# A change to a kernel

A Trainium2 kernel in raw Bass. Each change is traced through the code before it is run; then its result is given, and at the end why.

## The inputs

The reference program's inputs, by name, type and shape:

~~~text
L0_attn_x: float32 [1, 4096, 256]
L0_attn_in_proj_w: float32 [256, 512]
L0_attn_in_proj_b: float32 [512]
L0_attn_conv_w: float32 [256, 1, 3]
L0_attn_conv_b: float32 [256]
L0_attn_logit_a: float32 [256]
L0_attn_ssm_b: float32 [256]
L0_attn_ssm_c: float32 [256]
L0_attn_ssm_d: float32 [256]
L0_attn_out_proj_w: float32 [256, 256]
L0_attn_out_proj_b: float32 [256]
L0_attn_ln_w: float32 [256]
L0_attn_ln_b: float32 [256]
L0_ffn_W1: float32 [256, 1024]
L0_ffn_b1: float32 [1024]
L0_ffn_W2: float32 [1024, 256]
L0_ffn_b2: float32 [256]
L1_attn_w_qkv: float32 [768, 256]
L1_attn_w_out: float32 [256, 256]
L1_attn_b_out: float32 [256]
L1_ffn_slot_query: float32 [1, 16, 256]
L1_ffn_d_Wq: float32 [256, 256]
L1_ffn_d_Wk: float32 [256, 256]
L1_ffn_d_Wv: float32 [256, 256]
L1_ffn_d_Wo: float32 [256, 256]
L1_ffn_d_bq: float32 [256]
L1_ffn_d_bk: float32 [256]
L1_ffn_d_bv: float32 [256]
L1_ffn_d_bo: float32 [256]
L1_ffn_c_Wq: float32 [256, 256]
L1_ffn_c_Wk: float32 [256, 256]
L1_ffn_c_Wv: float32 [256, 256]
L1_ffn_c_Wo: float32 [256, 256]
L1_ffn_c_bq: float32 [256]
L1_ffn_c_bk: float32 [256]
L1_ffn_c_bv: float32 [256]
L1_ffn_c_bo: float32 [256]
L1_ffn_e_ln_g: float32 [16, 256]
L1_ffn_e_ln_b: float32 [16, 256]
L1_ffn_e_W1: float32 [16, 256, 1024]
L1_ffn_e_b1: float32 [16, 1024]
L1_ffn_e_Wg: float32 [16, 256, 1024]
L1_ffn_e_bg: float32 [16, 1024]
L1_ffn_e_W2: float32 [16, 1024, 256]
L1_ffn_e_b2: float32 [16, 256]
~~~

## The kernel

This version passes the check below. Parts that the changes do not touch are left out, as marked.

~~~python
import numpy as np
import concourse.bass as bass
from concourse import mybir
from contextlib import ExitStack
f32 = mybir.dt.float32
bf16 = mybir.dt.bfloat16
ALU = mybir.AluOpType
ACT = mybir.ActivationFunctionType
AX = mybir.AxisListType
ds = bass.ds
P = 128
T = 4096
D = 256
KD = D // P
TILES = T // P
CH = 512
NCH = T // CH
TPC = CH // P
F = 1024
KF = F // P
H = 16
HD = D // H
E = 16
PAIRS = H * E
EPS = 1e-5
SCALE = HD ** -0.5
# ... lines 27 to 45 left out
STATS = 5
class Steps:
    def __init__(self, engine, sem, base=0):
        self.engine, self.sem, self.at = engine, sem, base
    def add(self, instruction):
        instruction.then_inc(self.sem, 1)
        self.at = self.at + 1
    def wait(self):
        self.engine.wait_ge(self.sem, self.at)
# ... lines 55 to 57 left out
        self.at = self.at + 1
# ... lines 59 to 77 left out
def build(nc, A, out, stop=99):
    with ExitStack() as ctx:
        program(nc, A, out, ctx, stop)
def program(nc, A, out, ctx, stop):
    taken = set()
    def sb(name, shape, dt=f32, stack=ctx):
        name += "_again" * (name in taken)
        taken.add(name)
        return stack.enter_context(nc.sbuf_tensor(name, shape, dt))
    sems = {}
    def sem(name):
        if name not in sems:
            sems[name] = ctx.enter_context(nc.semaphore(name))
        return sems[name]
    X = sb("X", [P, TILES, D])
    mv = sb("mv", [P, TILES, 2])
    st6 = sb("st6", [P, TPC, 6])
    mv4 = sb("mv4", [P, TPC, 2])
    sd = sb("sd", [P, TILES])
    rstd = sb("rstd", [P, TILES])
    eps = sb("eps", [P, 1])
    ident = sb("ident", [P, P])
    identb = sb("identb", [P, P], bf16)
# ... lines 101 to 113 left out
    ps = ctx.enter_context(nc.psum_tensor("ps", [P, 8, CH], f32))
    front = [0, 0]
    def norm_tiles(dst, chunk, src=None, m=None, r=None):
        src, m, r = src or X, m or mv, r or rstd
        for t in range(TPC):
            k = chunk * TPC + t
            last = nc.vector.tensor_scalar(dst[:, t:t + 1, :], src[:, ds(k, 1), :], m[:, ds(k, 1), 0:1],
                                           r[:, ds(k, 1)], ALU.subtract, ALU.mult)
        return last
# ... lines 123 to 127 left out
    def stats(dve, steps, chunk, src=None, m=None):
        src, m = src or X, m or mv
        steps.wait_alone()
        for t in range(TPC):
            i = nc.vector.bn_stats(st6[:, t, :], src[:, ds(chunk * TPC + t, 1), :])
        steps.add(i)
        steps.wait_alone()
        for t in range(TPC):
            i = nc.vector.bn_aggr(mv4[:, t, :], st6[:, t, :])
        steps.add(i)
        steps.wait()
        steps.add(nc.vector.tensor_scalar(m[:, ds(chunk * TPC, TPC), :], mv4[:, :, :], 1.0, None, ALU.mult))
    def root(m=None):
        nc.scalar.activation(sd[:, :], (m or mv)[:, :, 1], ACT.Sqrt, bias=eps[:, :]).then_inc(sem("sd_ready"), 1)
    def reciprocal_of_root(dve, nth, dst=None):
# ... lines 143 to 166 stand in the diff
                             (W["lnw"], A["ln_w"].partition_broadcast(P)), (W["lnb"], A["ln_b"].partition_broadcast(P)),
                             (mask, A["c_mask"]), (slotsel, A["c_slot"]), (pick, A["c_pick"]), (cols, A["cols"]),
                             (rows16, A["rows16"]), (eb, A["eb"]), (bo_half, A["c_bo"].partition_broadcast(P)),
                             ]
                    later += [(dW[n], A[n].rearrange("(k p) f -> p k f", p=P)) for n in SLOT_W]
                    for dst, src in later:
                        sp.dma_start(dst[...], src).then_inc(sem("later_loaded"), 16)
                    sp.wait_ge(sem("later_loaded"), 16 * len(later))
# ... lines 175 to 186 stand in the diff
                            act.wait_ge(sem("down_done"), b8 + n + 1)
# ... lines 188 to 200 stand in the diff
                    pe.wait_ge(sem("nT_ready"), base + n)
                    transposes(nbuf[:, par]).then_inc(sem("transposed"), 1)
                def chunk(n, par):
                    pe.wait_ge(sem("nT_ready"), base + n + 1)
                    for f in range(KF):
                        pe.wait_ge(sem("relu_done"), (b8 + n) * KF + f + 1)
                        for k in range(KD):
                            i = nc.tensor.matmul(ps[:, 2 + f % 4, :], w1[:, k, f * P:(f + 1) * P], nT[:, par, k, :],
                                                 start=(k == 0), stop=(k == KD - 1))
                        i.then_inc(sem("up_done"), 1)
                    turn(n + 1, 1 - par)
                    pe.wait_ge(sem("relu_done"), (b8 + n + 1) * KF + 4)
                    pe.wait_ge(sem("x_updated"), b8 + n)
                    for t in range(TPC):
                        for f in range(KF):
                            i = nc.tensor.matmul(ps[:, 6 + t // 2, (t % 2) * D:(t % 2 + 1) * D],
                                                 hT[:, f, t * P:(t + 1) * P], w2[:, f, :],
# ... lines 218 to 255 stand in the diff
                    nc.vector.scalar_tensor_tensor(xc, ps[:, 6:8, :].rearrange("p b (t d) -> p (b t) d", d=D),
                                                   0.5, xc, ALU.mult, ALU.add).then_inc(sem("x_updated"), 1)
# ... lines 258 to 264 stand in the diff
    def scan_layer(W):
# ... lines 266 to 327 stand in the diff
                            for k in range(KD):
                                i = nc.tensor.matmul(ps[:, 2 + c, :], win[:, k, c * P:(c + 1) * P], nT[:, par, k, :],
# ... lines 330 to 446 stand in the diff
        with ExitStack() as s3:
            ring = sb("ring", [P, RING, 4 * F], stack=s3)
            nbuf = sb("s_nbuf", [P, 2, TPC, D], stack=s3)
            nT = sb("s_nT", [P, 2, KD, CH], stack=s3)
            zs = sb("zs", [P, KD, PAIRS], stack=s3)
            rsum = sb("rsum", [P, 2], stack=s3)
            pool_pairs(inst, n8, first, ring, nbuf, nT, zs, rsum)
            xq = sb("xq", [P, KD, PAIRS], stack=s3)
# ... lines 455 to 472 left out
    def pool_pairs(inst, n8, first, ring, nbuf, nT, zs, rsum):
        ring_of[0] = ring
        base, nbase = front
        front[0] += NCH + 1
        front[1] += 2 * NCH + 3
        with ExitStack() as s4:
# ... lines 479 to 488 left out
            with nc.Block() as block:
                @block.sync
                def _(sp):
                    unit_loads(sp, inst, range(RING))
                @block.scalar
                def _(act):
# ... lines 495 to 499 left out
                    def chunk(n, par):
                        turned(n + 1, 1 - par)
                        act.wait_ge(sem("pool_scored"), n8 + n + 1)
                        nc.scalar.activation(scores[:, :, ds(n * CH, CH)], ps[:, 2 + 2 * par:4 + 2 * par, :],
                                             ACT.Copy).then_inc(sem("scores_saved"), 1)
# ... lines 505 to 508 left out
                    def weigh(n, par):
                        act.wait_ge(sem("prob_turned"), inst * (NCH + 1) + n)
                        for c in range(2):
                            i = nc.scalar.activation(prob[:, par, c, :], scores[:, c, ds((n % NCH) * CH, CH)], ACT.Exp,
                                                     bias=nb[:, c:c + 1], scale=SCALE, accum_out=sums[:, c, ds(n % NCH, 1)])
# ... lines 514 to 520 left out
                def _(pe):
# ... lines 522 to 542 left out
                    def turn(n, par):
                        pe.wait_ge(sem("normed"), nbase + n + 1)
                        pe.wait_ge(sem("nT_ready"), base + n)
                        transposes(nbuf[:, par]).then_inc(sem("transposed"), 1)
# ... lines 547 to 566 left out
                    def pool(n, par):
                        pe.wait_ge(sem("probT_ready"), inst * (NCH + 1) + n + 1)
                        pe.wait_ge(sem("normed"), nbase + NCH + 2 + n + 1)
# ... lines 570 to 586 left out
                def _(dve):
                    s = Steps(dve, sem("pool_start"), inst * 5)
                    if first:
                        f = Steps(dve, sem("fold_step"))
# ... lines 591 to 594 left out
                            f.add(nc.vector.tensor_scalar(sqT[:, k, :], ps[:, 6, k * E:(k + 1) * E], cols[:, 0, k:k + 1], None, ALU.add))
                        f.wait()
                        for k in range(KD):
                            i = nc.vector.tensor_tensor(qb[:, k, :].rearrange("p (h s) -> p h s", h=H),
                                                        sqT[:, k, None, :].to_broadcast([P, H, E]),
                                                        mask[:, k, :, None].to_broadcast([P, H, E]), ALU.mult)
                        i.then_inc(sem("fold_dve"), 1)
                        dve.wait_ge(sem("fold_pe"), 3)
# ... lines 603 to 609 stand in the diff
                        dve.wait_ge(sem("transposed"), base + n + 1)
                        norm_tiles(nbuf[:, par], (n + 2) % NCH).then_inc(sem("normed"), 1)
                        dve.wait_ge(sem("scores_saved"), n8 + n + 1)
                        nc.vector.tensor_reduce(mx8[:, :, ds(n, 1)], scores[:, :, ds(n * CH, CH)], AX.X, ALU.max).then_inc(sem("chunk_max"), 1)
                    with dve.Fori(0, NCH // 2) as i:
                        chunk(2 * i, 0)
                        chunk(2 * i + 1, 1)
                    dve.wait_ge(sem("chunk_max"), n8 + NCH)
                    s.add(nc.vector.tensor_reduce(mx[:, :], mx8[:, :, :], AX.X, ALU.max))
                    s.wait()
                    s.add(nc.vector.tensor_tensor(mx[:, :], mx[:, :], pool_c[:, :], ALU.add))
                    s.wait()
                    s.add(nc.vector.tensor_tensor(nb[:, :], pool_c[:, :], mx[:, :], ALU.subtract))
                    s.wait()
                    nc.vector.tensor_scalar(nb[:, :], nb[:, :], SCALE, None, ALU.mult).then_inc(sem("shift_ready"), 1)
                    dve.wait_ge(sem("transposed"), base + NCH + 1)
                    norm_tiles(nbuf[:, 0], 0).then_inc(sem("normed"), 1)
# ... lines 627 to 629 left out
                    def pool(n, par):
                        dve.wait_ge(sem("pooled"), n8 + n)
                        norm_tiles(nbuf[:, 1 - par], (n + 1) % NCH).then_inc(sem("normed"), 1)
# ... lines 633 to 639 left out
                    s.wait()
# ... lines 641 to 643 left out
    def experts(inst, ring, zs, rsum, xq, xb, xm):
        W = dW
        with ExitStack() as s5:
# ... lines 647 to 653 left out
            hT = sb("e_hT", [P, KD, 32], stack=s5)
# ... lines 655 to 659 left out
            oT = sb("e_oT", [P, KD, E], stack=s5)
# ... lines 661 to 663 left out
            with nc.Block() as block:
                @block.sync
                def _(sp):
                    unit_loads(sp, inst, range(RING, UNITS))
                    sp.wait_ge(sem("y_rows"), inst + 1)
                    sp.dma_start(y16[:, :], ys[0:P:32, :].rearrange("j (g d) -> j g d", g=GROUPS)).then_inc(sem("y_loaded"), 16)
                @block.scalar
                def _(act):
# ... lines 672 to 837 left out
        base, nbase = front
# ... lines 839 to 858 left out
                    def _(sp):
                        ov = out.rearrange("a (n p) d -> (a p) n d", p=P)
                        for n in range(NCH):
                            sp.wait_ge(sem("xx_updated"), n8 + n + 1)
                            sp.dma_start(ov[:, n * TPC:(n + 1) * TPC, :], X[:, n * TPC:(n + 1) * TPC, :]).then_inc(sem("stored"), 16)
                        sp.wait_ge(sem("stored"), 16 * NCH)
                @block.gpsimd
                def _(pool):
                    pool.wait_ge(sem("bo_step"), 1)
                    with pool.Fori(0, NCH) as n:
                        pool.wait_ge(sem("normed"), nbase + n + 1)
                        xc = X[:, ds(n * TPC, TPC), :]
                        nc.gpsimd.tensor_tensor(xc, xc, bo_half[:, None, :].to_broadcast([P, TPC, D]), ALU.add).then_inc(sem("xbias_added"), 1)
# ... lines 872 to 880 left out
                    def step(n, par, tail):
                        if not (tail and n == NCH - 1):
                            weigh(n + 1, 1 - par)
                        act.wait_ge(sem("pr_turned"), n8 + n + 1)
                        act.wait_ge(sem("x_out"), n8 + n)
                        nc.scalar.activation(prT[:, :, :, :], ps[:, 4:6, :], ACT.Copy).then_inc(sem("prT_ready"), 1)
                        if not tail:
                            turned(n + 3, 1 - par)
# ... lines 889 to 895 left out
                    def turn(n, par):
                        pe.wait_ge(sem("normed"), nbase + n + 1)
                        pe.wait_ge(sem("nT_ready"), base + n)
                        transposes(nbuf[:, par]).then_inc(sem("transposed"), 1)
# ... lines 900 to 939 left out
                    def norm(n, par):
                        norm_tiles(nbuf[:, par], n % NCH).then_inc(sem("normed"), 1)
# ... lines 942 to 983 left out
    def attention():
        with ExitStack() as s7:
            wout = sb("wout", [P, KD, D], stack=s7)
            bout = sb("bout", [P, D], stack=s7)
            V = sb("V", [P, KT, D], stack=s7)
            parts = nc.dram_tensor("qk_parts", (2, SPLITS, D, T), bf16, kind="Internal").ap()
# ... lines 990 to 993 left out
    def project(wout, bout, V, parts):
        base, nbase = front
        front[0] += NCH + 1
        front[1] += NCH + 1
        with ExitStack() as s8:
# ... lines 999 to 1006 left out
            with nc.Block() as block:
# ... lines 1008 to 1013 left out
                    def chunk(n, par):
                        sp.wait_ge(sem("rotated"), (n - 1) * ITEMS) if not isinstance(n, int) or n > 1 else None
                        sp.dma_start(rope[:, par, :, :], A["c_rope"][:, :, ds(n * CH, CH)]).then_inc(sem(f"rope_loaded{par}"), 16)
# ... lines 1017 to 1033 left out
                def _(act):
# ... lines 1035 to 1056 left out
                def _(pe):
                    def turn(n, par):
                        pe.wait_ge(sem("normed"), nbase + n + 1)
                        pe.wait_ge(sem("nT_ready"), base + n)
                        transposes(nbuf[:, par]).then_inc(sem("transposed"), 1)
                    def chunk(n, par):
                        turn(n + 1, 1 - par)
                        pe.wait_ge(sem("nT_ready"), base + n + 1)
# ... lines 1065 to 1071 left out
                        for m in range(ITEMS):
                            pe.wait_ge(sem("banks_read"), n * ITEMS + m + 1)
                            for b in range(2):
                                at = 3 * D * b + m * P
# ... lines 1076 to 1085 left out
                def _(pool):
                    pool.sem_inc(sem("split_done"), ITEMS)
                    with pool.Fori(0, NCH) as n:
                        for m in range(ITEMS + 1):
                            if m < ITEMS:
                                pool.wait_ge(sem("first_done"), n * ITEMS + m + 1)
                                nc.gpsimd.tensor_tensor(tb[:, m, :], ta[:, m, :], part[:, m, 0, :], ALU.subtract).then_inc(sem("rest_done"), 1)
                            if m:
                                pool.wait_ge(sem("middle_done"), n * ITEMS + m)
                                nc.gpsimd.tensor_tensor(part[:, m - 1, 2, :], tb[:, m - 1, :], part[:, m - 1, 1, :], ALU.subtract).then_inc(sem("split_done"), 1)
# ... lines 1096 to 1102 stand in the diff
                        steps.at = n * ITEMS
                        dve.wait_ge(sem("transposed"), base + n)
                        norm_tiles(nbuf[:, 1 - par], (n + 1) % NCH).then_inc(sem("normed"), 1)
                        dve.wait_ge(sem(f"rope_loaded{par}"), 16 * (n // 2) + 16)
                        for m in range(ITEMS):
                            b = m % 2
                            scale = SCALE if m < 2 else 1.0
                            dve.wait_ge(sem("qk_done"), n * ITEMS + m + 1)
                            dve.wait_ge(sem("split_done"), n * ITEMS + m + 1)
                            steps.add(nc.vector.scalar_tensor_tensor(ta[:, m, :], ps[:, 2 + 2 * b, :], scale, rope[:, par, 0, :], ALU.mult, ALU.mult))
                            nc.vector.scalar_tensor_tensor(tb[:, m, :], ps[:, 3 + 2 * b, :], scale, rope[:, par, 1, :],
                                                           ALU.mult, ALU.mult).then_inc(sem("banks_read"), 1)
                            steps.wait()
# ... lines 1116 to 1120 left out
    def attend(V, O, parts):
        SC, AV, MB = 0, 4, 5
        SLOT0 = MAXES + 2 + AHEAD
        QL = 2 * TERMS * 16
        with ExitStack() as s9:
# ... lines 1126 to 1141 left out
            with nc.Block() as block:
                @block.sync
                def _(sp):
                    def load(h, b):
                        for r in range(TERMS):
                            at = slice(r * HD, (r + 1) * HD)
# ... lines 1148 to 1339 left out
    def project_out(wout, bout, O):
        base, nbase = front
        front[0] += NCH + 1
        front[1] += NCH + 2
        with ExitStack() as s10:
            nbuf = sb("o_nbuf", [P, 2, TPC, D], stack=s10)
            nT = sb("o_nT", [P, 2, KD, CH], stack=s10)
            Oh = O[:, 1:ROUNDS + 1, :, :, :].rearrange("p (h a) t j d -> p a h t j d", a=2)
            with nc.Block() as block:
                @block.gpsimd
                def _(pool):
                    with pool.Fori(0, NCH) as n:
                        xc = X[:, ds(n * TPC, TPC), :]
                        nc.gpsimd.tensor_tensor(xc, xc, bout[:, None, :].to_broadcast([P, TPC, D]), ALU.add).then_inc(sem("bout_added"), 1)
                @block.scalar
                def _(act):
                    def turned(n, par):
                        act.wait_ge(sem("transposed"), base + n + 1)
                        nc.scalar.activation(nT[:, par, :, :], ps[:, 0:2, :], ACT.Copy).then_inc(sem("nT_ready"), 1)
                    turned(0, 0)
                    with act.Fori(0, NCH // 2) as i:
                        turned(2 * i + 1, 1)
                        turned(2 * i + 2, 0)
                @block.tensor
                def _(pe):
                    def turn(n, par):
                        pe.wait_ge(sem("normed"), nbase + n + 1)
                        pe.wait_ge(sem("nT_ready"), base + n)
                        transposes(nbuf[:, par]).then_inc(sem("transposed"), 1)
# ... lines 1369 to 1382 left out
                def _(dve):
                    steps = Steps(dve, sem("out_step"))
                    PER = STATS
                    def gather(n, par):
# ... lines 1387 to 1389 left out
                        i.then_inc(sem("normed"), 1)
                    def chunk(n, par):
                        steps.at = n * PER
                        dve.wait_ge(sem("transposed"), base + n + 1)
# ... lines 1394 to 1396 left out
                        xc = X[:, ds(n * TPC, TPC), :]
                        nc.vector.tensor_tensor(xc, xc, ps[:, 6:8, :].rearrange("p b (t d) -> p (b t) d", d=D), ALU.add).then_inc(sem("wout_added"), 1)
                        dve.wait_ge(sem("wout_added"), n + 1)
                        stats(dve, steps, n)
                    gather(0, 0)
                    gather(1, 1)
                    with dve.Fori(0, NCH // 2) as i:
                        chunk(2 * i, 0)
                        chunk(2 * i + 1, 1)
    with ExitStack() as s1:
        W = {"w1": sb("w1", [P, KD, F], stack=s1), "w2": sb("w2", [P, KF, D], stack=s1), "b1": sb("b1", [P, KF], stack=s1),
             "b2h": sb("b2h", [P, D], stack=s1), "win": sb("win", [P, KD, 2 * D], stack=s1),
# ... lines 1409 to 1421 stand in the diff
        attention()
    if stop > 5:
        slots(1)
    if stop < 6:
        with nc.Block() as block:
            @block.sync
            def _(sp):
                sp.dma_start(out.rearrange("a (n p) d -> (a p) n d", p=P), X[:, :, :]).then_inc(sem("stored"), 16)
                sp.wait_ge(sem("stored"), 16)
def layout(i):
    g = {k: np.asarray(v) for k, v in i.items()}
    col = lambda v: np.ascontiguousarray(v.reshape(-1, P).T)
# ... lines 1434 to 1459 left out
def kernel(**inputs):
# ... lines 1461 to 1464 left out
    A = {n: nc.dram_tensor("in_" + n, a.shape, mybir.dt.from_np(a.dtype), kind="ExternalInput").ap() for n, a in arrays.items()}
# ... lines 1466 to 1469 left out
~~~

## The check

Each version is built for the chip and then run in the instruction-level simulator with its race detector on. The run must end, and the outputs must be finite and agree with the reference within bounds. A version can fail by a data race, a semaphore race, a deadlock, NaN or inf, wrong values, a read of memory that it has not written, or a refusal by the build. The simulator fills memory that was never written with NaN and refuses most reads of bytes that still belong to an earlier tile.

## Change 1, to the kernel above

~~~diff
--- before.py
+++ after.py
@@ -143,24 +143,28 @@
         dve.wait_ge(sem("sd_ready"), nth)
         nc.vector.reciprocal((dst or rstd)[:, :], sd[:, :]).then_inc(sem("rstd_ready"), 1)
         dve.wait_ge(sem("rstd_ready"), nth)
-    def ffn(inst, W, x_sems):
-        (base, nbase), b8 = front, inst * NCH
+    def ffn(inst, W):
+        (base, nbase), b8, b10 = front, inst * NCH, inst * (NCH + 2)
         front[0] += NCH + 1
         front[1] += NCH + 1
         w1, w2, b1, b2h, nbuf, nT, hT = (W[k] for k in ("w1", "w2", "b1", "b2h", "nbuf", "nT", "hT"))
+        Hb, mvH, rH, lnw, lnb = (W[k] for k in ("Hb", "mvH", "rH", "lnw", "lnb"))
         with nc.Block() as block:
             if inst == 0:
                 @block.sync
                 def _(sp):
                     xv = A["x"].rearrange("a (n p) d -> (a p) n d", p=P)
-                    for n in range(NCH):
-                        sp.dma_start(X[:, n * TPC:(n + 1) * TPC, :], xv[:, n * TPC:(n + 1) * TPC, :]).then_inc(x_sems[n], 16)
-                        if n == 0:
-                            sp.dma_start(w1[:, :, :], A["W1"].rearrange("(k p) f -> p k f", p=P)).then_inc(sem("w_loaded"), 16)
-                            sp.dma_start(w2[:, :, :], A["W2"].rearrange("(k p) f -> p k f", p=P)).then_inc(sem("w_loaded"), 16)
-                            sp.dma_start(ident[:, :], A["c_ident"]).then_inc(sem("w_loaded"), 16)
-                            sp.dma_start(b1[:, :], A["b1"]).then_inc(sem("w_loaded"), 16)
-                            sp.dma_start(b2h[:, :], A["b2"].partition_broadcast(P)).then_inc(sem("w_loaded"), 16)
+                    def load_x(n):
+                        sp.dma_start(X[:, n * TPC:(n + 1) * TPC, :], xv[:, n * TPC:(n + 1) * TPC, :]).then_inc(sem(f"x_loaded{n}"), 16)
+                    load_x(0)
+                    sp.dma_start(ident[:, :], A["c_ident"]).then_inc(sem("ident_loaded"), 16)
+                    sp.dma_start(w1[:, :, :], A["W1"].rearrange("(k p) f -> p k f", p=P)).then_inc(sem("w1_loaded"), 16)
+                    load_x(1)
+                    sp.dma_start(b1[:, :], A["b1"]).then_inc(sem("b_loaded"), 16)
+                    sp.dma_start(b2h[:, :], A["b2"].partition_broadcast(P)).then_inc(sem("b_loaded"), 16)
+                    sp.dma_start(w2[:, :, :], A["W2"].rearrange("(k p) f -> p k f", p=P)).then_inc(sem("w2_loaded"), 16)
+                    for n in range(2, NCH):
+                        load_x(n)
                     later = [(W["win"], A["in_proj_w"].rearrange("(k p) f -> p k f", p=P)),
                              (W["wo"], A["out_proj_w"].rearrange("(k p) f -> p k f", p=P)),
                              (W["c0"], A["ssm_cols"]), (W["ob"], A["out_proj_b"].partition_broadcast(P)),
@@ -175,12 +179,19 @@
             @block.scalar
             def _(act):
                 if inst == 0:
-                    act.wait_ge(sem("stats0"), NCH)
-                root()
-                act.wait_ge(sem("w_loaded"), 80)
-                act.preload_act_table(ACT.Relu)
+                    act.wait_ge(sem("const_ready"), 1)
+                    act.sem_inc(sem("relu_done"), 4)
+                else:
+                    root(mvH)
+                def root_of(n):
+                    act.wait_ge(sem("chunk_stats"), b10 + n + 1)
+                    c = (n % NCH) * TPC
+                    nc.scalar.activation(sd[:, ds(c, TPC)], mv[:, ds(c, TPC), 1], ACT.Sqrt, bias=eps[:, :]).then_inc(sem("root_done"), 1)
+                act.preload_act_table(ACT.Sqrt)
+                root_of(0)
+                root_of(1)
                 if inst == 0:
-                    act.sem_inc(sem("relu_done"), 4)
+                    act.wait_ge(sem("b_loaded"), 32)
                 def chunk(n, par):
                     for f in range(KF):
                         if f == 0:
@@ -188,13 +199,14 @@
                         act.wait_ge(sem("up_done"), (b8 + n) * KF + f + 1)
                         nc.scalar.activation(hT[:, f, :], ps[:, 2 + f % 4, :], ACT.Relu,
                                              bias=b1[:, f:f + 1]).then_inc(sem("relu_done"), 1)
+                    root_of(n + 2)
                 with act.Fori(0, NCH // 2) as i:
                     chunk(2 * i, 0)
                     chunk(2 * i + 1, 1)
             @block.tensor
             def _(pe):
                 if inst == 0:
-                    pe.wait_ge(sem("w_loaded"), 80)
+                    pe.wait_ge(sem("ident_loaded"), 16)
                     pe.sem_inc(sem("down_done"), 1)
                 def turn(n, par):
                     pe.wait_ge(sem("normed"), nbase + n + 1)
@@ -218,38 +230,79 @@
                                                  start=(f == 0), stop=(f == KF - 1))
                     i.then_inc(sem("down_done"), 1)
                 turn(0, 0)
+                if inst == 0:
+                    pe.wait_ge(sem("w1_loaded"), 16)
+                    pe.wait_ge(sem("w2_loaded"), 16)
                 with pe.Fori(0, NCH // 2) as i:
                     chunk(2 * i, 0)
                     chunk(2 * i + 1, 1)
+            if inst == 1:
+                @block.gpsimd
+                def _(pool):
+                    pool.wait_ge(sem("rstd_ready"), 2)
+                    with pool.Fori(0, NCH) as n:
+                        hc = Hb[:, ds(n * TPC, TPC), :]
+                        xc = X[:, ds(n * TPC, TPC), :]
+                        steps = Steps(pool, sem("fin_step"), 3 * n)
+                        for t in range(TPC):
+                            k = n * TPC + t
+                            i = nc.gpsimd.tensor_scalar(Hb[:, ds(k, 1), :], Hb[:, ds(k, 1), :], mvH[:, ds(k, 1), 0:1],
+                                                        rH[:, ds(k, 1)], ALU.subtract, ALU.mult)
+                        steps.add(i)
+                        steps.wait()
+                        steps.add(nc.gpsimd.tensor_tensor(hc, hc, lnw[:, None, :].to_broadcast([P, TPC, D]), ALU.mult))
+                        steps.wait()
+                        steps.add(nc.gpsimd.tensor_tensor(hc, hc, lnb[:, None, :].to_broadcast([P, TPC, D]), ALU.add))
+                        steps.wait()
+                        nc.gpsimd.tensor_tensor(xc, xc, hc, ALU.add).then_inc(sem("fin_done"), 1)
+                    pool.sem_inc(sem("fin_done"), 2)
             @block.vector
             def _(dve):
+                def recip(n):
+                    dve.wait_ge(sem("root_done"), b10 + n + 1)
+                    c = (n % NCH) * TPC
+                    nc.vector.reciprocal(rstd[:, ds(c, TPC)], sd[:, ds(c, TPC)]).then_inc(sem("rstd_chunk"), 1)
                 if inst == 0:
                     s = Steps(dve, sem("dve_start"))
                     s.add(nc.vector.memset(eps[:, :], EPS))
                     s.add(nc.vector.memset(ones[:, :], 1.0))
                     s.add(nc.vector.memset(zeros[:, :], 0.0))
-                    for n in range(NCH):
-                        dve.wait_ge(x_sems[n], 16)
+                    s.wait()
+                    dve.sem_inc(sem("const_ready"), 1)
+                    for n in range(2):
+                        dve.wait_ge(sem(f"x_loaded{n}"), 16)
                         stats(dve, s, n)
                         s.wait()
-                        dve.sem_inc(sem("stats0"), 1)
-                    dve.wait_ge(sem("w_loaded"), 80)
-                    s.add(nc.vector.tensor_scalar(b2h[:, :], b2h[:, :], 0.5, None, ALU.mult))
-                    s.add(nc.vector.tensor_copy(identb[:, :], ident[:, :]))
-                    s.wait()
-                reciprocal_of_root(dve, 1 + 3 * inst)
-                PER = 1 + STATS
-                steps = Steps(dve, sem("ffn_dve"), b8 * PER)
+                        dve.sem_inc(sem("chunk_stats"), 1)
+                else:
+                    s = Steps(dve, sem("fin_start"))
+                    reciprocal_of_root(dve, 2, rH)
+                    for n in range(2):
+                        dve.wait_ge(sem("fin_done"), n + 1)
+                        stats(dve, s, n)
+                        s.wait()
+                        dve.sem_inc(sem("chunk_stats"), 1)
+                recip(0)
+                dve.wait_ge(sem("rstd_chunk"), b10 + 1)
+                PER = 1 + STATS * (1 + inst)
+                steps = Steps(dve, sem(f"ffn_dve{inst}"))
                 norm_tiles(nbuf[:, 0], 0).then_inc(sem("normed"), 1)
+                recip(1)
                 def turned(n, par):
                     dve.wait_ge(sem("transposed"), base + n + 1)
                     nc.vector.tensor_copy(nT[:, par, :, :], ps[:, 0:2, :]).then_inc(sem("nT_ready"), 1)
                 def chunk(n, par):
-                    steps.at = (n + b8) * PER
+                    steps.at = n * PER
+                    dve.wait_ge(sem("rstd_chunk"), b10 + n + 2)
                     dve.wait_ge(sem("transposed"), base + n)
                     norm_tiles(nbuf[:, 1 - par], (n + 1) % NCH).then_inc(sem("normed"), 1)
                     dve.wait_ge(sem("up_done"), (b8 + n) * KF)
                     turned(n + 1, 1 - par)
+                    if inst:
+                        dve.wait_ge(sem("fin_done"), n + 3)
+                        stats(dve, steps, (n + 2) % NCH)
+                    steps.wait()
+                    dve.sem_inc(sem("chunk_stats"), 1)
                     dve.wait_ge(sem("down_done"), b8 + n + 2)
                     xc = X[:, ds(n * TPC, TPC), :]
                     steps.wait()
@@ -258,7 +311,16 @@
                     dve.wait_ge(sem("x_updated"), b8 + n + 1)
                     steps.add(nc.vector.tensor_tensor(xc, xc, b2h[:, None, :].to_broadcast([P, TPC, D]), ALU.add))
                     stats(dve, steps, n)
+                    recip(n + 2)
                 turned(0, 0)
+                if inst == 0:
+                    for n in range(2, NCH):
+                        dve.wait_ge(sem(f"x_loaded{n}"), 16)
+                        stats(dve, s, n)
+                    dve.wait_ge(sem("b_loaded"), 32)
+                    s.add(nc.vector.tensor_scalar(b2h[:, :], b2h[:, :], 0.5, None, ALU.mult))
+                    s.add(nc.vector.tensor_copy(identb[:, :], ident[:, :]))
+                    s.wait()
                 with dve.Fori(0, NCH // 2) as i:
                     chunk(2 * i, 0)
                     chunk(2 * i + 1, 1)
@@ -266,62 +328,62 @@
         base, nbase = front
         front[0] += NCH + 1
         front[1] += NCH + 2
-        nbuf, nT, win, wo, c0, ob, lnw, lnb = (W[k] for k in ("nbuf", "nT", "win", "wo", "c0", "ob", "lnw", "lnb"))
+        nbuf, nT, win, wo, c0, ob = (W[k] for k in ("nbuf", "nT", "win", "wo", "c0", "ob"))
+        uT, Hb, mvH = (W[k] for k in ("uT", "Hb", "mvH"))
         BU, BV, W0, W1, W2, CB, LOGIT, SB, SC, SD = range(10)
         with ExitStack() as s2:
-            uT = sb("uT", [P, NCH + 1, KD, CH], stack=s2)
             vT = sb("vT", [P, KD, T + 2], stack=s2)
-            Hb = uT[:, 0:NCH, :, :].rearrange("p n k c -> p (n k c)").rearrange("p (n d) -> p n d", d=D)
-            mvH = sb("mvH", [P, TILES, 2], stack=s2)
-            rH = sb("rH", [P, TILES], stack=s2)
             decay = sb("decay", [P, KD], stack=s2)
             decays = sb("decays", [P, KD, CH], stack=s2)
-            t1 = sb("t1", [P, CH], stack=s2)
-            vl = W["hT"][:, 0:2, :]
-            bv = W["hT"][:, 2:4, :]
-            dv = W["hT"][:, 4:6, :]
-            hs = W["hT"][:, 6:8, :]
-            hl = sb("hl", [P, KD], stack=s2)
-            y = hs
-            oT = sb("oT", [P, 2, KD, CH], stack=s2)
-            rn = sb("rn", [P, TPC, D], stack=s2)
+            t1 = sb("t1", [P, 2, KD, CH], stack=s2)
+            hs = sb("hs", [P, 2, KD, CH], stack=s2)
+            bv, dv = ([W["hT"][:, 4 * par + 2 * m:4 * par + 2 * m + 2, :] for par in range(2)] for m in range(2))
+            oT = t1
+            rn = nbuf
             col = lambda j, k: c0[:, j, k:k + 1]
+            cols_of = lambda n: vT[:, :, ds(n * CH, CH)]
             with nc.Block() as block:
                 @block.scalar
                 def _(act):
                     root()
                     nc.scalar.activation(decay[:, :], c0[:, LOGIT, :], ACT.Sigmoid).then_inc(sem("decay_ready"), 1)
                     act.preload_act_table(ACT.Silu)
-                    def project(n):
-                        for k in range(KD):
-                            act.wait_ge(sem("uv_done"), 2 * n + 1)
-                            nc.scalar.activation(uT[:, ds(n, 1), k, :], ps[:, 2 + k:3 + k, :], ACT.Identity, bias=col(BU, k))
-                        for k in range(KD):
-                            act.wait_ge(sem("uv_done"), 2 * n + 2)
-                            i = nc.scalar.activation(vT[:, k, ds((n % NCH) * CH + 1, CH)], ps[:, 4 + k, :], ACT.Silu, bias=col(BV, k))
-                        i.then_inc(sem("uv_saved"), 1)
                     def turned(n, par):
                         act.wait_ge(sem("transposed"), base + n + 1)
                         nc.scalar.activation(nT[:, par, :, :], ps[:, 0:2, :], ACT.Copy).then_inc(sem("nT_ready"), 1)
                     def chunk(n, par):
                         turned(n + 1, 1 - par)
-                        project(n + 1)
-                        act.wait_ge(sem("y_ready"), n + 1)
-                        nc.scalar.activation(y[:, :, :], y[:, :, :], ACT.Silu).then_inc(sem("gate_ready"), 1)
+                        for k in range(KD):
+                            act.wait_ge(sem("uv_done"), 2 * n + 1)
+                            nc.scalar.activation(uT[:, ds(n, 1), k, :], ps[:, 2 + k:3 + k, :], ACT.Identity, bias=col(BU, k))
+                        for k in range(KD):
+                            act.wait_ge(sem("uv_done"), 2 * n + 2)
+                            i = nc.scalar.activation(vT[:, k, ds(n * CH + 1, CH)], ps[:, 4 + k, :], ACT.Silu, bias=col(BV, k))
+                        i.then_inc(sem("uv_saved"), 1)
+                        act.wait_ge(sem("uv_saved"), n + 1)
+                        act.wait_ge(sem("conv_done"), n)
+                        for k in range(KD):
+                            i = nc.scalar.activation(t1[:, par, k, :], vT[:, k, ds(n * CH, CH)], ACT.Identity,
+                                                     bias=col(CB, k), scale=col(W0, k))
+                        i.then_inc(sem("t1_ready"), 1)
                     turned(0, 0)
-                    project(0)
                     with act.Fori(0, NCH // 2) as i:
                         chunk(2 * i, 0)
                         chunk(2 * i + 1, 1)
-                    act.wait_ge(sem("h_saved"), NCH)
-                    root(mvH)
+                    act.sem_inc(sem("uv_saved"), 1)
+                    with act.Fori(0, NCH) as n:
+                        act.wait_ge(sem("y_done"), n + 2)
+                        nc.scalar.activation(cols_of(n), cols_of(n), ACT.Silu).then_inc(sem("gate_ready"), 1)
+                    act.sem_inc(sem("gate_ready"), 1)
                 @block.tensor
                 def _(pe):
+                    pe.wait_ge(sem("later_loaded"), 32)
                     def turn(n, par):
                         pe.wait_ge(sem("normed"), nbase + n + 1)
                         pe.wait_ge(sem("nT_ready"), base + n)
                         transposes(nbuf[:, par]).then_inc(sem("transposed"), 1)
                     def project(n, par):
+                        turn(n + 1, 1 - par)
                         pe.wait_ge(sem("nT_ready"), base + n + 1)
                         pe.wait_ge(sem("uv_saved"), n)
                         for c in range(2 * KD):
@@ -330,117 +392,132 @@
                                                      start=(k == 0), stop=(k == KD - 1))
                             if c % KD == KD - 1:
                                 i.then_inc(sem("uv_done"), 1)
-                    def chunk(n, par):
-                        turn(n + 1, 1 - par)
-                        project(n + 1, 1 - par)
+                    def output(n, par):
                         pe.wait_ge(sem("gated"), n + 1)
                         pe.wait_ge(sem("h_saved"), n)
                         for t in range(TPC):
                             for k in range(KD):
-                                i = nc.tensor.matmul(ps[:, 6 + t // 2, (t % 2) * D:(t % 2 + 1) * D],
+                                i = nc.tensor.matmul(ps[:, 6 - 2 * par + t // 2, (t % 2) * D:(t % 2 + 1) * D],
                                                      oT[:, par, k, t * P:(t + 1) * P], wo[:, k, :],
                                                      start=(k == 0), stop=(k == KD - 1))
                         i.then_inc(sem("wo_done"), 1)
                     turn(0, 0)
-                    project(0, 0)
                     with pe.Fori(0, NCH // 2) as i:
-                        chunk(2 * i, 0)
-                        chunk(2 * i + 1, 1)
+                        project(2 * i, 0)
+                        project(2 * i + 1, 1)
+                    with pe.Fori(0, NCH // 2) as i:
+                        output(2 * i, 0)
+                        output(2 * i + 1, 1)
                 @block.gpsimd
                 def _(pool):
-                    def chunk(n, par):
-                        for k in range(KD):
-                            pool.wait_ge(sem("conv_done"), 2 * n + k + 1)
-                            pool.sem_inc(sem("conv_seen"), 1)
-                            nc.gpsimd.tensor_scalar(bv[:, k, :], vl[:, k, :], col(SB, k), None, ALU.mult)
-                            nc.gpsimd.tensor_scalar(dv[:, k, :], vl[:, k, :], col(SD, k), None, ALU.mult).then_inc(sem("bd_ready"), 1)
+                    def terms(n, par):
+                        pool.wait_ge(sem("y_done"), n)
+                        pool.wait_ge(sem("conv_done"), n + 2)
+                        pool.sem_inc(sem("conv_seen"), 1)
+                        for k in range(KD):
+                            v = vT[:, k, ds(n * CH, CH)]
+                            nc.gpsimd.tensor_scalar(bv[par][:, k, :], v, col(SB, k), None, ALU.mult)
+                            i = nc.gpsimd.tensor_scalar(dv[par][:, k, :], v, col(SD, k), None, ALU.mult)
+                        i.then_inc(sem("bd_ready"), 1)
+                    def residual(n, par):
+                        pool.wait_ge(sem("h_saved"), n)
+                        pool.sem_inc(sem("rn_seen"), 1)
+                        for t in range(TPC):
+                            k = n * TPC + t
+                            i = nc.gpsimd.tensor_scalar(rn[:, par, t:t + 1, :], X[:, ds(k, 1), :], mv[:, ds(k, 1), 0:1],
+                                                        rstd[:, ds(k, 1)], ALU.subtract, ALU.mult)
+                        i.then_inc(sem("rn_ready"), 1)
                         pool.wait_ge(sem("rn_ready"), n + 1)
-                        nc.gpsimd.tensor_tensor(rn[:, :, :], rn[:, :, :], ob[:, None, :].to_broadcast([P, TPC, D]),
+                        nc.gpsimd.tensor_tensor(rn[:, par, :, :], rn[:, par, :, :], ob[:, None, :].to_broadcast([P, TPC, D]),
                                                 ALU.add).then_inc(sem("rnb_ready"), 1)
                     with pool.Fori(0, NCH // 2) as i:
-                        chunk(2 * i, 0)
-                        chunk(2 * i + 1, 1)
-                    pool.wait_ge(sem("h_saved"), NCH)
-                    with pool.Fori(0, NCH) as n:
-                        xc = X[:, ds(n * TPC, TPC), :]
-                        nc.gpsimd.tensor_tensor(xc, xc, lnb[:, None, :].to_broadcast([P, TPC, D]), ALU.add).then_inc(sem("xb_ready"), 1)
+                        terms(2 * i, 0)
+                        terms(2 * i + 1, 1)
+                    pool.wait_ge(sem("transposed"), base + NCH + 1)
+                    with pool.Fori(0, NCH // 2) as i:
+                        residual(2 * i, 0)
+                        residual(2 * i + 1, 1)
                 @block.vector
                 def _(dve):
                     s = Steps(dve, sem("scan_start"))
-                    s.add(nc.vector.memset(hl[:, :], 0.0))
+                    s.add(nc.vector.memset(hs[:, 1, :, CH - 1:CH], 0.0))
                     s.add(nc.vector.memset(vT[:, :, 0:1], 0.0))
                     s.add(nc.vector.memset(vT[:, :, T + 1:T + 2], 0.0))
                     s.add(nc.vector.memset(decays[:, :, :], 1.0))
                     s.wait()
+                    dve.sem_inc(sem("conv_done"), 1)
+                    dve.sem_inc(sem("y_done"), 1)
+                    dve.sem_inc(sem("h_saved"), 1)
                     dve.wait_ge(sem("decay_ready"), 1)
                     for k in range(KD):
                         s.add(nc.vector.tensor_scalar(decays[:, k, :], decays[:, k, :], decay[:, k:k + 1], None, ALU.mult))
                     s.wait()
-                    reciprocal_of_root(dve, 2)
-                    norm_tiles(nbuf[:, 0], 0).then_inc(sem("normed"), 1)
-                    norm_tiles(nbuf[:, 1], 1).then_inc(sem("normed"), 1)
-                    PER = 8 + STATS
+                    reciprocal_of_root(dve, 1)
+                    def norm(n, par):
+                        norm_tiles(nbuf[:, par], n % NCH).then_inc(sem("normed"), 1)
+                    PER = 2 * KD
                     steps = Steps(dve, sem("scan_dve"))
-                    def chunk(n, par):
-                        steps.at = n * PER
+                    def convolve(n, par):
                         dve.wait_ge(sem("uv_saved"), n + 2)
-                        for k in range(KD):
-                            v = lambda o: vT[:, k, ds(n * CH + o, CH)]
-                            steps.wait()
-                            steps.add(nc.vector.tensor_scalar(t1[:, :], v(0), col(W0, k), col(CB, k), ALU.mult, ALU.add))
-                            steps.wait()
-                            steps.add(nc.vector.scalar_tensor_tensor(t1[:, :], v(1), col(W1, k), t1[:, :], ALU.mult, ALU.add))
-                            steps.wait()
-                            dve.wait_ge(sem("bd_ready"), 2 * n)
-                            nc.vector.scalar_tensor_tensor(vl[:, k, :], v(2), col(W2, k), t1[:, :], ALU.mult,
-                                                           ALU.add).then_inc(sem("conv_done"), 1)
-                            dve.wait_ge(sem("conv_done"), 2 * n + k + 1)
-                        dve.wait_ge(sem("h_saved"), n)
-                        norm_tiles(rn, n).then_inc(sem("rn_ready"), 1)
-                        dve.wait_ge(sem("gated"), n)
-                        for k in range(KD):
-                            dve.wait_ge(sem("bd_ready"), 2 * n + k + 1)
-                            steps.add(nc.vector.tensor_tensor_scan(hs[:, k, :], decays[:, k, :], bv[:, k, :], hl[:, k:k + 1],
-                                                                   ALU.mult, ALU.add))
+                        dve.wait_ge(sem("t1_ready"), n + 1)
+                        v = lambda o, k: vT[:, k, ds(n * CH + o, CH)]
+                        for k in range(KD):
+                            steps.add(nc.vector.scalar_tensor_tensor(t1[:, par, k, :], v(1, k), col(W1, k), t1[:, par, k, :], ALU.mult, ALU.add))
                         steps.wait()
-                        steps.add(nc.vector.tensor_copy(hl[:, :], hs[:, :, CH - 1]))
+                        for k in range(KD):
+                            i = nc.vector.scalar_tensor_tensor(v(0, k), v(2, k), col(W2, k), t1[:, par, k, :], ALU.mult, ALU.add)
+                        i.then_inc(sem("conv_done"), 1)
+                    def scan(n, par):
+                        dve.wait_ge(sem("bd_ready"), n + 1)
+                        dve.wait_ge(sem("y_done"), n + 1)
+                        for k in range(KD):
+                            steps.add(nc.vector.tensor_tensor_scan(hs[:, par, k, :], decays[:, k, :], bv[par][:, k, :],
+                                                                   hs[:, 1 - par, k, CH - 1:CH], ALU.mult, ALU.add))
                         steps.wait()
                         for k in range(KD):
-                            i = nc.vector.scalar_tensor_tensor(y[:, k, :], hs[:, k, :], col(SC, k), dv[:, k, :], ALU.mult, ALU.add)
-                        i.then_inc(sem("y_ready"), 1)
+                            i = nc.vector.scalar_tensor_tensor(vT[:, k, ds(n * CH, CH)], hs[:, par, k, :], col(SC, k), dv[par][:, k, :],
+                                                               ALU.mult, ALU.add)
+                        i.then_inc(sem("y_done"), 1)
+                    def step(n, par, tail=False):
+                        steps.at = KD + n * PER
+                        if not tail:
+                            dve.wait_ge(sem("transposed"), base + n + 3)
+                            norm(n + 4, par)
+                        if not (tail and n == NCH - 1):
+                            convolve(n + 1, 1 - par)
+                        scan(n, par)
+                    norm(0, 0)
+                    norm(1, 1)
+                    for n in range(2):
                         dve.wait_ge(sem("transposed"), base + n + 1)
-                        norm_tiles(nbuf[:, par], (n + 2) % NCH).then_inc(sem("normed"), 1)
+                        norm(2 + n, n)
+                    convolve(0, 0)
+                    with dve.Fori(0, NCH // 2 - 1) as i:
+                        step(2 * i, 0)
+                        step(2 * i + 1, 1)
+                    step(NCH - 2, 0, True)
+                    step(NCH - 1, 1, True)
+                    gsteps = Steps(dve, sem("h_step"))
+                    def gate(n, par):
                         dve.wait_ge(sem("gate_ready"), n + 1)
+                        chunk = n % NCH
+                        nc.vector.tensor_tensor(oT[:, par, :, :], cols_of(chunk), uT[:, ds(chunk, 1), :, :].rearrange("p a k c -> p (a k) c"),
+                                                ALU.mult).then_inc(sem("gated"), 1)
+                    def output(n, par):
+                        gsteps.at = n * (1 + STATS)
                         dve.wait_ge(sem("wo_done"), n)
-                        nc.vector.tensor_tensor(oT[:, par, :, :], y[:, :, :], uT[:, ds(n, 1), :, :].rearrange("p a k c -> p (a k) c"), ALU.mult).then_inc(sem("gated"), 1)
+                        gate(n + 1, 1 - par)
                         dve.wait_ge(sem("rnb_ready"), n + 1)
                         dve.wait_ge(sem("wo_done"), n + 1)
-                        steps.add(nc.vector.tensor_tensor(Hb[:, ds(n * TPC, TPC), :], rn[:, :, :],
-                                                          ps[:, 6:8, :].rearrange("p b (t d) -> p (b t) d", d=D), ALU.add))
-                        stats(dve, steps, n, Hb, mvH)
-                        steps.wait()
+                        gsteps.add(nc.vector.tensor_tensor(Hb[:, ds(n * TPC, TPC), :], rn[:, par, :, :],
+                                                           ps[:, 6 - 2 * par:8 - 2 * par, :].rearrange("p b (t d) -> p (b t) d", d=D), ALU.add))
+                        gsteps.wait()
                         dve.sem_inc(sem("h_saved"), 1)
+                        stats(dve, gsteps, n, Hb, mvH)
+                    gate(0, 0)
                     with dve.Fori(0, NCH // 2) as i:
-                        chunk(2 * i, 0)
-                        chunk(2 * i + 1, 1)
-                    reciprocal_of_root(dve, 3, rH)
-                    FPER = 3 + STATS
-                    fin = Steps(dve, sem("scan_fin"))
-                    with dve.Fori(0, NCH) as n:
-                        fin.at = n * FPER
-                        hc = Hb[:, ds(n * TPC, TPC), :]
-                        xc = X[:, ds(n * TPC, TPC), :]
-                        for t in range(TPC):
-                            k = n * TPC + t
-                            i = nc.vector.tensor_scalar(Hb[:, ds(k, 1), :], Hb[:, ds(k, 1), :], mvH[:, ds(k, 1), 0:1],
-                                                        rH[:, ds(k, 1)], ALU.subtract, ALU.mult)
-                        fin.add(i)
-                        fin.wait()
-                        fin.add(nc.vector.tensor_tensor(hc, hc, lnw[:, None, :].to_broadcast([P, TPC, D]), ALU.mult))
-                        fin.wait()
-                        dve.wait_ge(sem("xb_ready"), n + 1)
-                        fin.add(nc.vector.tensor_tensor(xc, xc, hc, ALU.add))
-                        stats(dve, fin, n)
+                        output(2 * i, 0)
+                        output(2 * i + 1, 1)
     def slots(inst):
         n8 = inst * NCH
         first = inst == 0
@@ -603,7 +680,7 @@
                         nc.vector.tensor_copy(pool_q[:, :, :], ps[:, 7, :].rearrange("p (k e) -> p k e", k=KD))
                         nc.vector.tensor_copy(pool_c[:, :], ps[:, 6, 0:2]).then_inc(sem("fold_dve"), 1)
                         dve.wait_ge(sem("fold_dve"), 3)
-                    reciprocal_of_root(dve, 5 + inst * 2)
+                    reciprocal_of_root(dve, 3 + inst * 2)
                     norm_tiles(nbuf[:, 0], 0).then_inc(sem("normed"), 1)
                     norm_tiles(nbuf[:, 1], 1).then_inc(sem("normed"), 1)
                     def chunk(n, par):
@@ -1096,7 +1173,7 @@
                 @block.vector
                 def _(dve):
                     dve.sem_inc(sem("banks_read"), 2)
-                    reciprocal_of_root(dve, 6)
+                    reciprocal_of_root(dve, 4)
                     steps = Steps(dve, sem("rot_step"))
                     norm_tiles(nbuf[:, 0], 0).then_inc(sem("normed"), 1)
                     def chunk(n, par):
@@ -1409,13 +1486,14 @@
              "wo": sb("wo", [P, KD, D], stack=s1), "c0": sb("c0", [P, 12, KD], stack=s1),
              "ob": sb("ob", [P, D], stack=s1), "lnw": sb("lnw", [P, D], stack=s1), "lnb": sb("lnb", [P, D], stack=s1),
              "nbuf": sb("nbuf", [P, 2, TPC, D], stack=s1), "nT": sb("nT", [P, 2, KD, CH], stack=s1),
-             "hT": sb("hT", [P, KF, CH], stack=s1)}
-        x_sems = [sem(f"x_loaded{n}") for n in range(NCH)]
-        ffn(0, W, x_sems)
+             "hT": sb("hT", [P, KF, CH], stack=s1),
+             "uT": sb("uT", [P, NCH, KD, CH], stack=s1), "mvH": sb("mvH", [P, TILES, 2], stack=s1), "rH": sb("rH", [P, TILES], stack=s1)}
+        W["Hb"] = W["uT"][:, :, :, :].rearrange("p n k c -> p (n k c)").rearrange("p (n d) -> p n d", d=D)
+        ffn(0, W)
         if stop > 1:
             scan_layer(W)
         if stop > 2:
-            ffn(1, W, x_sems)
+            ffn(1, W)
     if stop > 3:
         slots(0)
     if stop > 4:
~~~

### Trace

1. Hunks in order.
 - `ffn`: `x_sems` replaced by `x_loaded{n}`, and `w_loaded` by `ident_loaded`, `w1_loaded`, `w2_loaded`, `b_loaded`. Per-chunk roots use `chunk_stats`, `root_done`, `rstd_chunk` over `mv`, `sd`, `rstd`.
 - `ffn` inst 1: a GpSimd block finishes `Hb` into `X`, with `fin_step` and `fin_done`. DVE does prelude stats, and `PER` becomes 6 or 11.
 - `scan_layer`: `uT`, `Hb`, `mvH`, `rH` move to `W`; `t1`, `hs` get one buffer for each `par`, `oT = t1`, `rn = nbuf`. Convolution and scan work in place in `vT`. Output banks are 6,7 and 4,5. `gate_ready` and `uv_saved` get a trailing `sem_inc`.
 - `reciprocal_of_root` indices become 3, 5 and 4. The allocations move to `s1`.

2. Root numbering. `ffn(0)` no longer calls `root()`. `sd_ready` gets 1 in the scan, 2 in `ffn(1)` by `root(mvH)`, then 3, 4, 5 in slots 0, attention and slots 1. The new constants 1, 2, 3, 4, 5 match.

3. Chunk counters. `chunk_stats` gets 2 in the prelude and 8 in the loop, so 10 = NCH+2 per instance, equal to `b10`. `root_of(n + 2)` at n=7 asks for 10 in instance 0 and 20 in instance 1; both arrive. `recip` follows the same count, and `rstd_chunk` at n=7 is asked for `b10 + 9`, already given by `recip(8)` at n=6.

4. Can ACT and DVE block each other in `ffn`? At chunk 0 DVE norms tile group 1, turns it, raises `chunk_stats`, then waits `down_done`. ACT runs its eight relus before `root_of(2)`, so PE finishes the down product. DVE reaches `recip(2)` after raising what ACT needs. The order repeats at n=3 and n=7 without a cycle.

5. Step counts. In instance 0 a chunk adds 1 + 5 = 6; in instance 1 it adds 5 + 1 + 5 = 11. `PER = 1 + STATS * (1 + inst)` gives 6 and 11. The body of `wait_alone` is left out apart from its single count; STATS 5 agrees with two such counts plus three adds.

6. First loads. PE waits for `ident` before `turn(0, 0)` and for both weights before its loop. ACT waits 32 on `b_loaded` before using `b1`; DVE waits 32 before halving `b2h`. Both are full totals, so no partial DMA count is trusted. `eps` is covered by `const_ready`, raised after `s.wait()`.

7. Does ACT read the `vT` pad before the memset? At n=0 `act.wait_ge(sem("conv_done"), n)` is trivial. The chain memset, `s.wait()`, `normed`, `transposed`, `nT_ready`, `uv_done` still puts ACT after it.

8. In-place convolution. Chunk n writes columns 512n to 512n+511 and reads up to 512n+513. Chunk n+1 begins at 512n+512, which is untouched. `convolve(n)` waits `uv_saved` n+2, so the next chunk's first columns exist; at n=7 the ninth count comes from `act.sem_inc(sem("uv_saved"), 1)`. Before it, ACT's last chunk ran `act.wait_ge(sem("uv_saved"), n + 1)`, that is 8, so all eight real increments have landed. That trailing increment is safe.

9. Scan buffers. `conv_done`, `y_done` and `h_saved` each start at 1. `t1[par]` is rewritten at `conv_done` n, meaning convolution n-2 is done. `bv[par]` is rewritten at `y_done` n, meaning scan n-2 is done. `hs[1]` holds the zero that scan 0 reads. `steps.at` is 2 before step 0, 26 before step 6, 30 before step 7, consistent with the adds.

10. `rn = nbuf`: could GpSimd overwrite `nbuf` while `norm(9)` writes it? `transposed` base+9 alone covers only `norm(8)`. But `terms(7)` waited `conv_done` 9, which is `convolve(7)` at step 6, issued after `norm(9)` at step 5. The VectorE queue is strict FIFO, as the Trainium skill's PSUM page states, and `convolve(7)` follows several waits on later DVE steps. The question closes.

11. Output banks. n even uses 6,7 and n odd 4,5. PE waits `h_saved` n, which means the bank pair of n-2 was added and waited. Banks 4,5 were last read by ACT's Silu, before `y_done` and so before `gated`. `gate(8)` reads `uT` chunk 0, now `Hb` chunk 0: written bytes, and its product is unused.

12. Gate increments. ACT runs `nc.scalar.activation(cols_of(n), cols_of(n), ACT.Silu).then_inc(sem("gate_ready"), 1)` eight times, then `act.sem_inc(sem("gate_ready"), 1)`. Does ACT wait for the eighth activation first? Unlike step 8, no line waits on `gate_ready` on ACT. The Trainium skill's PSUM page says a sequencer instruction waits only for earlier instructions to be dispatched, so its increment can land while the engine works. With seven activations complete and the eighth in flight, the bare increment makes the value 8.

13. Who waits for 8? `gate(7)` from `output(6)` asks `dve.wait_ge(sem("gate_ready"), n + 1)` with n=7. The value 8 may be seven activations plus the bare increment, yet DVE then reads `cols_of(7)`. Does another wait order DVE behind the eighth Silu? `wo_done` 6 concerns PE on earlier chunks; `rnb_ready` and `h_saved` concern other engines. No printed line does. On timing DVE reaches `gate(7)` only after seven gates and six output chunks, so stale data is unlikely; the ambiguity in the wait stays.

14. The same shape in `ffn(1)`. GpSimd's last add does `.then_inc(sem("fin_done"), 1)`, followed by `pool.sem_inc(sem("fin_done"), 2)` with no wait. At chunk 5 DVE waits `fin_done` 8 and reads X chunk 7. Seven completions plus 2 give 9 before the eighth add lands. `fin_step` is waited before that add, not after it.

15. Remaining places. `fin_step` uses 3n+1 to 3n+3, matching three adds. The GpSimd operands are all in SBUF. Space: the scan drops the ninth `uT` chunk, `oT` and `rn`, and adds the larger `t1` and `hs`; 88,480 bytes become 86,424, so it shrinks. Each `Hb` chunk is 4·256 = 1024 elements, the same as a `uT` chunk.

16. Weighing. Dataflow, counts and buffers close. What remains is two trailing increments that the sequencer can post before the engine's last counted instruction. `gate_ready` is met first, in the scan, and `fin_done` second. Both match a wait that different increments can meet. The doubt is whether the detector treats a sequencer increment as ordered behind the same engine's work; if it does, the version passes. A semaphore race is the forecast.

Verdict before the run: it fails with a semaphore race (chance of passing: 40 in 100).

### Result

The version failed with a semaphore race.

~~~text
SemaphoreRace: Activation (I-1042) increments semaphore 133:gate_ready from 8 to 9 and is not ordered after DVE (I-1744)'s wait for it >= 1, which can be met by Activation (I-1039) (incremented it to 1) and also by this update: on hardware the wait may pass after either.
~~~

## Trying a fix

Step 12 names it: I-1042 is the bare `act.sem_inc(sem("gate_ready"), 1)`, taking 8 to 9, and I-1744 is likely `gate(0)`'s wait for 1. It needs ordering after ACT's counted completions; waiting for `NCH` supplies that. Step 14's `fin_done` needs the same on GpSimd.

~~~diff
--- before.py
+++ after.py
@@ -256,4 +256,5 @@
                         steps.wait()
                         nc.gpsimd.tensor_tensor(xc, xc, hc, ALU.add).then_inc(sem("fin_done"), 1)
+                    pool.wait_ge(sem("fin_done"), NCH)
                     pool.sem_inc(sem("fin_done"), 2)
             @block.vector
@@ -375,4 +376,5 @@
                         act.wait_ge(sem("y_done"), n + 2)
                         nc.scalar.activation(cols_of(n), cols_of(n), ACT.Silu).then_inc(sem("gate_ready"), 1)
+                    act.wait_ge(sem("gate_ready"), NCH)
                     act.sem_inc(sem("gate_ready"), 1)
                 @block.tensor
~~~

Each semaphore starts at 0 and gets eight increments from its own loop, so a wait for 8 ends without help from another engine's later work. The bare increments then follow every counted completion, and the totals stay 9 and 10. No buffer or step count changes. The remaining risk is a fault in `ffn(1)` or later that the stop in the scan hid; the printed counts there close, so a pass is likely. Chance of passing: 86 in 100.

The patched version passed the check.

The run confirms that the wait on `gate_ready` clears the reported race and that both waits let the program end with right outputs; the patched version was not run on a chip. It cures the fault: each bare increment follows eight counted completions. ACT and GpSimd now wait for their last counted instruction at the end of their loops, and nothing else is given up. No run tested the `fin_done` wait alone, so its need is not proven.

## Why change 1 failed

The rule that decides the case: for a wait for at least a count, an increment that the wait did not count is safe when it is ordered after the wait, or after the increments that the wait counted. The message shows it applied to a sequencer increment. Before the change `gate_ready` had no bare increment, so only the Silu activations could meet DVE's waits. There was no `fin_done` either, since DVE finished `Hb` itself.

On a chip nothing orders the eighth Silu before `gate(7)` reads `cols_of(7)`. However, DVE arrives there after seven gates and six output chunks, so whether stale values would occur is unclear (not run).

The trace in hindsight. The forecast was right. Steps 12 and 13 decided it and hold. Step 13 followed the wait for 8, while the message names the wait for 1; the cause is the same.

The result settles step 16's doubt: the checker does not take a sequencer increment as ordered behind that engine's compute work with no wait or explicit drain between them. Step 14's `fin_done` was not reported; the failing run stopped in the scan, and the patched version mends it with its own wait for `NCH`. Step 8's clearance of `uv_saved` agrees with the pass: that increment already stood behind a wait for 8 and was left as it was. Step 5 leaned on the unprinted body of `wait_alone`.

To carry over. When a bare `sem_inc` is added after counted engine instructions on the same semaphore, check that the issuing engine first waits for those counts to land or drains, or waits for a signal raised after the other engine's earlier waits.
